# A change to a kernel

A Trainium2 kernel in Tile for eight cores. Each change is traced through the code before it is run; then its result is given, and at the end why.

## The inputs

From the reference program:

~~~python
kernel_name = 'mk_xattn_ffn_d1_seqx_r4_a83ddf'
~~~

The reference program's inputs, by name, type and shape, before any split over the cores:

~~~text
x: bfloat16 [8, 256, 256]
ctx_1024: bfloat16 [8, 120, 256]
L0_xattn_Wq: bfloat16 [256, 512]
L0_xattn_Wkv: bfloat16 [256, 1024]
L0_xattn_null_kv: bfloat16 [2, 64]
L0_xattn_ln_q_g: bfloat16 [512]
L0_xattn_ln_q_b: bfloat16 [512]
L0_xattn_ln_out_g: bfloat16 [512]
L0_xattn_ln_out_b: bfloat16 [512]
L0_xattn_Wout: bfloat16 [512, 256]
L0_ffn_norm_weight: bfloat16 [256]
L0_ffn_router_w: bfloat16 [8, 256]
L0_ffn_router_b: bfloat16 [8]
L0_ffn_fc1_w: bfloat16 [8, 1024, 256]
L0_ffn_fc1_b: bfloat16 [8, 1024]
L0_ffn_fc2_w: bfloat16 [8, 256, 1024]
L0_ffn_fc2_b: bfloat16 [8, 256]
~~~

## The kernel

This version passes the check below.

~~~python
from concourse import mybir
import concourse.bass as bass
A = mybir.AluOpType
F = mybir.ActivationFunctionType
AX = mybir.AxisListType
BF = mybir.dt.bfloat16
F32 = mybir.dt.float32
I32 = mybir.dt.int32
EPS = 1e-5
MESH = ("core_a", "core_b", "hbm")
GROUPS = [list(range(8))]
NIT = 6
def input_shard_spec():
    return {
        "x": (MESH, None, None),
        "ctx_1024": (MESH, None, None),
        "L0_ffn_fc1_w": (MESH, None, None),
        "L0_ffn_fc1_b": (MESH, None),
        "L0_ffn_fc2_w": (MESH, None, None),
        "L0_ffn_fc2_b": (MESH, None),
    }
def kernel(tc, ins, outs):
    nc = tc.nc
    with tc.sbuf_pool(name="sb", bufs=1) as sb, tc.psum_pool(name="pp", bufs=1) as pp, nc.allow_low_precision("exact small counts"):
        sh = {
            "pe": sb.tile([128, 256], F32, name="pe"),
            "pea": sb.tile([128, 8, 2], F32, name="pea"),
            "xa": sb.tile([128, 8, 512], BF, name="xa"),
            "slr": sb.tile([128, 8, 2], F32, name="slr"),
            "ya0": sb.tile([128, 8, 256], BF, name="ya0"),
            "ya1": sb.tile([128, 8, 256], BF, name="ya1"),
            **{f"fa{t}{q}": sb.tile([128, 8, 256], BF, name=f"fa{t}{q}") for t in range(2) for q in range(2)},
        }
        with tc.manual_schedule():
            with tc.collective(replica_groups=GROUPS, shared_outs=[t[:] for t in sh.values()], sems=len(sh)) as cc:
                build(tc, nc, sb, pp, ins, outs, sh, cc, dict(zip(sh, cc.sems)))
def build(tc, nc, sb, pp, ins, outs, sh, cc, sems):
    PE, V, S, G, D = nc.tensor, nc.vector, nc.scalar, nc.gpsimd, nc.sync
    x, ctx = ins["x"][0], ins["ctx_1024"][0]
    wq, wkv, nkv = ins["L0_xattn_Wq"], ins["L0_xattn_Wkv"], ins["L0_xattn_null_kv"]
    wout = ins["L0_xattn_Wout"]
    def sbt(name, shape, dt=BF):
        return sb.tile(shape, dt, name=name)
    def ps(bank, name, shape, dt=F32):
        return pp.tile(shape, dt, name=name, tag=f"bank{bank}")
    def mm(out, lhsT, rhs, start=True, stop=True):
        PE.matmul(out, lhsT, rhs, start=start, stop=stop)
    wqs = sbt("wqs", [128, 2, 512])
    S.dma_start(out=wqs[:], in_=wq[:, :].rearrange("(k p) f -> p k f", p=128))
    rowg = sbt("rowg", [4, 128])
    S.dma_start(out=rowg[:], in_=ins["L0_xattn_ln_out_g"][:].rearrange("(k p) -> k p", p=128))
    S.preload_act_table_set("natural_log_exp_and_others")
    xt = sbt("xt", [128, 2, 256])
    D.dma_start(out=xt[:], in_=x.rearrange("(t p) f -> p t f", p=128))
    cx = sbt("cx", [120, 256])
    D.dma_start(out=cx[:], in_=ctx)
    gqr = sbt("gqr", [128, 512])
    D.dma_start(out=gqr[:], in_=ins["L0_xattn_ln_q_g"][:].unsqueeze(0).to_broadcast([128, 512]))
    wo = sbt("wo", [128, 4, 256])
    D.dma_start(out=wo[:], in_=wout[:, :].rearrange("(k p) f -> p k f", p=128))
    wks = sbt("wks", [128, 2, 512])
    wvs = sbt("wvs", [128, 2, 512])
    D.dma_start(out=wks[:], in_=wkv[:, 0:512].rearrange("(k p) f -> p k f", p=128))
    nkr = sbt("nkr", [1, 2, 64])
    D.dma_start(out=nkr[:], in_=nkv[0:1, :].unsqueeze(1).to_broadcast([1, 2, 64]))
    bqr = sbt("bqr", [128, 512])
    D.dma_start(out=bqr[:], in_=ins["L0_xattn_ln_q_b"][:].unsqueeze(0).to_broadcast([128, 512]))
    D.dma_start(out=wvs[:], in_=wkv[:, 512:1024].rearrange("(k p) f -> p k f", p=128))
    vs = sbt("vs", [121, 8, 64])
    D.dma_start(out=vs[120:121, :, :], in_=nkv[1:2, :].unsqueeze(1).to_broadcast([1, 8, 64]))
    rbr = sbt("rbr", [128, 8])
    D.dma_start(out=rbr[:], in_=ins["L0_ffn_router_b"][:].unsqueeze(0).to_broadcast([128, 8]))
    f1 = sbt("f1", [128, 8, 256])
    D.dma_start(out=f1[:], in_=ins["L0_ffn_fc1_w"][0].rearrange("(k p) h -> p k h", p=128))
    f2 = sbt("f2", [128, 2, 1024])
    D.dma_start(out=f2[:], in_=ins["L0_ffn_fc2_w"][0].rearrange("(k p) f -> p k f", p=128))
    b1row = sbt("b1row", [4, 2, 128])
    D.dma_start(out=b1row[:], in_=ins["L0_ffn_fc1_b"][0].rearrange("(i a p) -> a i p", a=4, p=128))
    b2r = sbt("b2r", [128, 256])
    D.dma_start(out=b2r[:], in_=ins["L0_ffn_fc2_b"][:, :].to_broadcast([128, 256]))
    zb = sbt("zb", [128, 512])
    V.memset(zb[:], 0.0)
    def warm(k, n=256, bank=7):
        dm = ps(bank, "dm", [128, 512])
        for _ in range(k):
            mm(dm[:, 0:n], zb[:, 0:128], zb[:, 0:n])
    pi = sbt("pi", [128, 1], I32)
    G.iota(pi[:], pattern=[[0, 1]], base=0, channel_multiplier=1)
    jrow = sbt("jrow", [128, 16], F32)
    G.iota(jrow[:], pattern=[[1, 16]], base=0, channel_multiplier=0, allow_small_or_imprecise_dtypes=True)
    ones = sbt("ones", [128, 256])
    G.memset(ones[:], 1.0)
    ident = sbt("ident", [128, 128])
    G.affine_select(out=ident[:], in_=ones[:, 0:128], pattern=[[-1, 128]], compare_op=A.is_equal, fill=0.0, base=0, channel_multiplier=1)
    rows = sbt("rows", [8, 256])
    G.dma_start(out=rows[0:4, 0:128], in_=ins["L0_xattn_ln_out_b"][:].rearrange("(k p) -> k p", p=128))
    G.dma_start(out=rows[0:2, 128:256], in_=ins["L0_ffn_norm_weight"][:].rearrange("(k p) -> k p", p=128))
    rws = sbt("rws", [8, 256])
    G.dma_start(out=rws[:], in_=ins["L0_ffn_router_w"][:, :])
    epsc = sbt("epsc", [128, 2], F32)
    G.memset(epsc[:, 0:1], EPS)
    G.memset(epsc[:, 1:2], EPS * EPS)
    blk = sbt("blk", [128, 2])
    G.memset(blk[:], 0.0)
    G.memset(blk[0:64, 0:1], 0.125)
    G.memset(blk[64:128, 1:2], 0.125)
    onesf = sbt("onesf", [128, 128], F32)
    G.memset(onesf[:], 1.0)
    ctxbd = sbt("ctxbd", [128, 4, 128])
    G.memset(ctxbd[:], 0.0)
    ind = sbt("ind", [8, 4, 128])
    G.tensor_copy(ind[:].rearrange("h j (a d) -> h (j a) d", a=2), ident[0:8, 0:8].unsqueeze(2).to_broadcast([8, 8, 64]))
    ind4 = sbt("ind4", [4, 4, 128])
    pji = sbt("pji", [128, 1], I32)
    V.tensor_scalar(pji[:], pi[:], 15, None, A.bitwise_and)
    pf = sbt("pf", [128, 1], F32)
    V.tensor_copy(pf[:], pi[:])
    pj = sbt("pj", [128, 1], F32)
    V.tensor_copy(pj[:], pji[:])
    cid = sbt("cid", [128, 2], F32)
    V.tensor_scalar(cid[:, 0:1], pf[:], 1.0, None, A.add)
    V.tensor_scalar(cid[:, 1:2], pf[:], 129.0, None, A.add)
    mask16 = sbt("mask16", [128, 16])
    V.tensor_scalar(mask16[:], jrow[:], pj[:], None, A.is_equal)
    cst = sbt("cst", [128, NIT], F32)
    for i in range(NIT):
        st = 16.0 ** -(i + 1)
        sn = st / 16 if i + 1 < NIT else 0.0
        V.tensor_scalar(cst[:, i:i + 1], pj[:], sn - st, -st, A.mult, A.add)
    bas = sbt("bas", [128, NIT + 1], F32)
    V.tensor_scalar(bas[:, 0:1], pj[:], 1.0 / 16, None, A.mult)
    mc = sbt("mc", [128, NIT + 1], F32)
    V.memset(mc[:, 0:1], 0.0)
    warm(5, 512, 0)
    mvx = sbt("mvx", [128, 2, 2], F32)
    xc = [sbt(f"xc{t}", [128, 256]) for t in range(2)]
    st6 = [sbt(f"stx{t}", [128, 6], F32) for t in range(2)]
    for t in range(2):
        V.bn_stats(st6[t][:], xt[:, t, :])
    for t in range(2):
        V.bn_aggr(mvx[:, t, :], st6[t][:])
    for t in range(2):
        V.tensor_scalar(xc[t][:], xt[:, t, :], mvx[:, t, 0:1], None, A.subtract)
    wm = sbt("wm", [128, 2], F32)
    junk = sbt("junk", [128, 512])
    for k in range(2):
        S.activation(junk[:], wqs[:, k, :], F.Copy, scale=1.0 / 512, accum_out=wm[:, k:k + 1])
    pxT = ps(1, "pxT", [128, 2, 256], BF)
    for t in range(2):
        for h in range(2):
            PE.transpose(pxT[:, h, t * 128:(t + 1) * 128], xt[:, t, h * 128:(h + 1) * 128], ident[:])
    warm(1, 512, 0)
    prow = ps(2, "prow", [128, 32], BF)
    PE.transpose(prow[:, 0:4], rowg[:], ident[0:4, 0:4])
    pxc = ps(3, "pxc", [128, 2, 256], BF)
    for t in range(2):
        for h in range(2):
            PE.transpose(pxc[:, h, t * 128:(t + 1) * 128], xc[t][:, h * 128:(h + 1) * 128], ident[:])
    pcx = ps(4, "pcx", [128, 2, 120], BF)
    for k in range(2):
        PE.transpose(pcx[:, k, :], cx[:, k * 128:(k + 1) * 128], ident[0:120, 0:120])
    woT = sbt("woT", [128, 2, 512])
    def wo_t(bank, h):
        p = ps(bank, f"pwo{h}", [128, 512], BF)
        for j in range(4):
            PE.transpose(p[:, j * 128:(j + 1) * 128], wo[:, j, h * 128:(h + 1) * 128], ident[:])
        return p
    pwo0 = wo_t(5, 0)
    cxT = sbt("cxT", [128, 2, 120])
    xcT = [sbt(f"xcT{t}", [128, 2, 128]) for t in range(2)]
    xT = sbt("xT", [128, 2, 256])
    cols = sbt("cols", [128, 10], F32)
    wc = [sbt(f"wc{k}", [128, 512]) for k in range(2)]
    wcg = [sbt(f"wcg{k}", [128, 512]) for k in range(2)]
    epsq = sbt("epsq", [128, 2], F32)
    V.tensor_scalar(wc[0][:], wqs[:, 0, :], wm[:, 0:1], None, A.subtract)
    V.tensor_copy(xcT[0][:], pxc[:, :, 0:128])
    S.copy(xcT[1][:], pxc[:, :, 128:256])
    S.copy(cols[:, 0:4], prow[:, 0:4])
    V.tensor_scalar(wc[1][:], wqs[:, 1, :], wm[:, 1:2], None, A.subtract)
    V.tensor_copy(cxT[:], pcx[:])
    V.tensor_scalar(epsq[:], mvx[:, :, 1], EPS, EPS, A.add, A.mult)
    for k in range(2):
        V.tensor_tensor(wcg[k][:], wc[k][:], gqr[:], A.mult)
    q0 = [ps(6 + t, f"q0{t}", [128, 512]) for t in range(2)]
    for t in range(2):
        for k in range(2):
            mm(q0[t][:], xcT[t][:, k, :], wc[k][:], k == 0, k == 1)
    pwo1 = wo_t(3, 1)
    V.tensor_copy(woT[:, 0, :], pwo0[:])
    V.tensor_copy(woT[:, 1, :], pwo1[:])
    V.tensor_copy(xT[:], pxT[:])
    pk = ps(4, "pk", [128, 4, 128])
    nkf = nkr[:].rearrange("p a d -> p (a d)")
    for j in range(4):
        for k in range(2):
            mm(pk[:, j, 0:120], wks[:, k, j * 128:(j + 1) * 128], cxT[:, k, :], k == 0, k == 1)
    for j in range(4):
        mm(pk[:, j, 120:121], nkf, ones[0:1, 0:1])
    q1 = [ps((5, 0)[t], f"q1{t}", [128, 512]) for t in range(2)]
    for t in range(2):
        for k in range(2):
            mm(q1[t][:], xcT[t][:, k, :], wcg[k][:], k == 0, k == 1)
    gn = sbt("gn", [128, 8])
    dg = sbt("dg", [128, 4, 128])
    G.tensor_scalar(gn[:, 0:4], cols[:, 0:4], -1.0 / 512, None, A.mult)
    G.tensor_tensor(dg[:], ident[:].unsqueeze(1).to_broadcast([128, 4, 128]), cols[:, 0:4].unsqueeze(2).to_broadcast([128, 4, 128]), A.mult)
    G.tensor_copy(ind4[:], ident[0:4, 0:4].unsqueeze(2).to_broadcast([4, 4, 128]))
    PE.transpose(prow[:, 4:8], rows[0:4, 0:128], ident[0:4, 0:4])
    PE.transpose(prow[:, 8:10], rows[0:2, 128:256], ident[0:2, 0:2])
    for k in range(2):
        PE.transpose(prow[:, 16 + 8 * k:24 + 8 * k], rws[:, k * 128:(k + 1) * 128], ident[0:8, 0:8])
    pv = ps(3, "pv", [120, 512])
    for k in range(2):
        mm(pv[:], cxT[:, k, :], wvs[:, k, :], k == 0, k == 1)
    pwx = [ps(6, "pwx0", [128, 2, 256])]
    def project(j):
        o = pwx[j // 2][:, j % 2, :]
        for i in range(4):
            mm(o, gn[:, i:i + 1].to_broadcast([128, 128]), wo[:, i, :], i == 0, False)
        mm(o, dg[:, j, :], wo[:, j, :], False, True)
    project(0)
    project(1)
    ssq = sbt("ssq", [128, 2], F32)
    lnq = sbt("lnq", [128, 2], F32)
    aq = sbt("aq", [128, 2], F32)
    for t in range(2):
        S.activation(junk[:], q0[t][:], F.Square, accum_out=ssq[:, t:t + 1])
        S.activation(lnq[:, t:t + 1], ssq[:, t:t + 1], F.Ln, bias=epsq[:, t:t + 1], scale=1.0 / 512)
        S.activation(aq[:, t:t + 1], lnq[:, t:t + 1], F.Exp, scale=-0.5)
    u = [sbt(f"u{t}", [128, 8, 64], F32) for t in range(2)]
    mxq = [sbt(f"mxq{t}", [128, 8], F32) for t in range(2)]
    us = [sbt(f"us{t}", [128, 8, 64], F32) for t in range(2)]
    ex = [sbt(f"ex{t}", [128, 512]) for t in range(2)]
    exT = [sbt(f"exT{t}", [128, 4, 128]) for t in range(2)]
    nmk = sbt("nmk", [128, 4], F32)
    w1 = sbt("w1", [128, 2, 8], F32)
    w1hl = sbt("w1hl", [128, 2, 16])
    w1c = sbt("w1c", [128, 2, 8], F32)
    whl = sbt("whl", [128, 2, 16])
    wx = sbt("wx", [128, 4, 265])
    wlo = sbt("wlo", [128, 4, 8])
    ekT = sbt("ekT", [128, 4, 121])
    ek = sbt("ek", [121, 4, 128])
    pek = ps(7, "pek", [121, 4, 128], BF)
    for t in range(2):
        V.scalar_tensor_tensor(u[t][:].rearrange("p h d -> p (h d)"), q1[t][:], aq[:, t:t + 1], bqr[:], A.mult, A.add)
        if t == 0:
            V.tensor_reduce(nmk[:], pk[:, :, 0:121], AX.X, A.max, negate=True)
        V.tensor_reduce(mxq[t][:], u[t][:], AX.X, A.max)
    G.tensor_tensor(us[0][:], u[0][:], mxq[0][:].unsqueeze(2).to_broadcast([128, 8, 64]), A.subtract)
    S.copy(cols[:, 4:10], prow[:, 4:10])
    for k in range(2):
        S.activation(w1[:, k, :], prow[:, 16 + 8 * k:24 + 8 * k], F.Copy, scale=cols[:, 8 + k:9 + k])
    S.copy(vs[0:120, :, :].rearrange("p a b -> p (a b)"), pv[:])
    for j in range(4):
        S.activation(ekT[:, j, :], pk[:, j, 0:121], F.Exp, bias=nmk[:, j:j + 1])
        PE.transpose(pek[:, j, :], ekT[:, j, :], ident[:])
    G.tensor_copy(gn[:, 4:8], cols[:, 4:8])
    G.tensor_copy(w1hl[:, :, 0:8], w1[:])
    G.tensor_tensor(w1hl[:, :, 8:16], w1[:], w1hl[:, :, 0:8], A.subtract)
    G.memset(wx[:, :, 256:257], 1.0)
    S.copy(ek[:], pek[:])
    S.activation(ex[0][:], us[0][:].rearrange("p h d -> p (h d)"), F.Exp)
    pm = ps(2, "pm", [128, 8])
    for k in range(2):
        for c2 in range(2):
            mm(pm[:], ones[:, 0:128], w1hl[:, k, c2 * 8:(c2 + 1) * 8], k + c2 == 0, k + c2 == 2)
    V.scalar_tensor_tensor(w1c[:], pm[:].unsqueeze(1).to_broadcast([128, 2, 8]), -1.0 / 256, w1[:], A.mult, A.add)
    V.tensor_tensor(us[1][:], u[1][:], mxq[1][:].unsqueeze(2).to_broadcast([128, 8, 64]), A.subtract)
    G.tensor_copy(whl[:, :, 0:8], w1c[:])
    G.tensor_tensor(whl[:, :, 8:16], w1c[:], whl[:, :, 0:8], A.subtract)
    pbw = ps(5, "pbw", [128, 256])
    for j in range(4):
        mm(pbw[:], gn[:, 4 + j:5 + j].to_broadcast([128, 128]), wo[:, j, :], j == 0, j == 3)
    pcc = ps(1, "pcc", [128, 4, 128])
    vsf = vs[:].rearrange("p a b -> p (a b)")
    for j in range(4):
        mm(pcc[:, j, :], ek[:, j, :], vsf[:, j * 128:(j + 1) * 128])
    pks = ps(4, "pks", [128, 4])
    for j in range(4):
        mm(pks[:, j:j + 1], ek[:, j, :], ones[0:121, 0:1])
    pex = [None] * 2
    pex[0] = ps(0, "pex0", [128, 4, 128], BF)
    for j in range(4):
        PE.transpose(pex[0][:, j, :], ex[0][:, j * 128:(j + 1) * 128], ident[:])
    S.copy(exT[0][:], pex[0][:])
    S.activation(ex[1][:], us[1][:].rearrange("p h d -> p (h d)"), F.Exp)
    pZ = ps(7, "pZ", [128, 4, 8])
    for j in range(4):
        for h in range(2):
            for c2 in range(2):
                mm(pZ[:, j, :], woT[:, h, j * 128:(j + 1) * 128], whl[:, h, c2 * 8:(c2 + 1) * 8], h + c2 == 0, h + c2 == 2)
    Zs = sbt("Zs", [128, 4, 8], F32)
    Zhl = sbt("Zhl", [128, 2, 4, 8])
    gz = sbt("gz", [128, 4, 8], F32)
    pwx.append(ps(2, "pwx1", [128, 2, 256]))
    project(2)
    rks = sbt("rks", [128, 4], F32)
    V.reciprocal(rks[:], pks[:])
    for a in range(2):
        sl = slice(a * 64, (a + 1) * 64)
        V.tensor_tensor(ctxbd[sl, :, sl], pcc[sl, :, sl], rks[sl, :].unsqueeze(2).to_broadcast([64, 4, 64]), A.mult)
    pex[1] = ps(0, "pex1", [128, 4, 128], BF)
    for j in range(4):
        PE.transpose(pex[1][:, j, :], ex[1][:, j * 128:(j + 1) * 128], ident[:])
    S.copy(Zs[:], pZ[:])
    S.copy(wx[:, 0:2, 0:256], pwx[0][:])
    G.tensor_copy(Zhl[:, 0], Zs[:])
    G.tensor_tensor(Zhl[:, 1], Zs[:], Zhl[:, 0], A.subtract)
    G.tensor_tensor(gz[:], Zs[:], cols[:, 0:4].unsqueeze(2).to_broadcast([128, 4, 8]), A.mult)
    rden = [sbt(f"rden{t}", [128, 8]) for t in range(2)]
    rdT = [sbt(f"rdT{t}", [8, 128]) for t in range(2)]
    pnum, prd, prt, nums, pden = [None] * 2, [None] * 2, [None] * 2, [None] * 2, [None] * 2
    oT = [sbt(f"oT{t}", [128, 4, 128]) for t in range(2)]
    oq = [sbt(f"oq{t}", [128, 4, 128]) for t in range(2)]
    pm2 = ps(7, "pm2", [128, 8])
    for t in range(2):
        pden[t] = ps(4, f"pden{t}", [128, 8])
        for j in range(4):
            mm(pden[t][:, 2 * j:2 * j + 2], exT[t][:, j, :], blk[:])
        V.reciprocal(rden[t][:], pden[t][:])
        if t == 0:
            V.tensor_copy(exT[1][:], pex[1][:])
        pnum[t] = ps((3, 1)[t], f"pnum{t}", [128, 4, 128])
        for j in range(4):
            mm(pnum[t][:, j, :], ctxbd[:, j, :], exT[t][:, j, :])
        nums[t] = sbt(f"nums{t}", [128, 4, 128], F32)
        S.copy(nums[t][:], pnum[t][:])
        if t == 0:
            prt[0] = ps(0, "prt0", [8, 128], BF)
            PE.transpose(prt[0][:], rden[0][:], ident[:])
            V.tensor_copy(rdT[0][:], prt[0][:])
            for i in range(4):
                for c2 in range(2):
                    mm(pm2[:], gn[:, i:i + 1].to_broadcast([128, 128]), Zhl[:, c2, i, :], i + c2 == 0, i + c2 == 4)
    prt[1] = ps(4, "prt1", [8, 128], BF)
    PE.transpose(prt[1][:], rden[1][:], ident[:])
    V.tensor_copy(rdT[1][:], prt[1][:])
    project(3)
    for t in range(2):
        prd[t] = ps((6, 3)[t], f"prd{t}", [128, 4, 128])
        for j in range(4):
            mm(prd[t][:, j, :], ind[:, j, :], rdT[t][:])
    m2 = sbt("m2", [128, 8], F32)
    S.copy(m2[:], pm2[:])
    S.copy(wx[:, 2:4, 0:256], pwx[1][:])
    wxw = sbt("wxw", [128, 4, 8], F32)
    G.tensor_tensor(wxw[:], gz[:], m2[:].unsqueeze(1).to_broadcast([128, 4, 8]), A.add)
    G.tensor_copy(wx[:, :, 257:265], wxw[:])
    G.tensor_tensor(wlo[:], wxw[:], wx[:, :, 257:265], A.subtract)
    V.tensor_tensor(oT[0][:], nums[0][:], prd[0][:], A.mult)
    V.tensor_tensor(oT[1][:], nums[1][:], prd[1][:], A.mult)
    pxw = ps(7, "pxw", [128, 2, 8])
    for j in range(4):
        for c2 in range(2):
            mm(pxw[:], gn[:, 4 + j:5 + j].to_broadcast([128, 128]), Zhl[:, c2, j, :].unsqueeze(1).to_broadcast([128, 2, 8]), j + c2 == 0, False)
    for t in range(2):
        for h in range(2):
            for c2 in range(2):
                mm(pxw[:, t, :], xT[:, h, t * 128:(t + 1) * 128], whl[:, h, c2 * 8:(c2 + 1) * 8], False, t + h + c2 == 3)
    bw = sbt("bw", [128, 256], F32)
    xw = sbt("xw", [128, 2, 8], F32)
    S.copy(bw[:], pbw[:])
    for t in range(2):
        S.activation(oq[t][:], oT[t][:], F.Square)
    S.copy(xw[:], pxw[:])
    xb = sbt("xb", [128, 2, 256], F32)
    for t in range(2):
        G.tensor_tensor(xb[:, t, :], xt[:, t, :], bw[:], A.add)
    identf = sbt("identf", [128, 128], F32)
    G.affine_select(out=identf[:], in_=onesf[:], pattern=[[-1, 128]], compare_op=A.is_equal, fill=0.0, base=0, channel_multiplier=1)
    iotac = sbt("iotac", [128, 256])
    G.iota(iotac[:], pattern=[[1, 256]], base=1, channel_multiplier=0, allow_small_or_imprecise_dtypes=True)
    neg = sbt("neg", [128, 128])
    G.memset(neg[:], -1.0)
    tri0 = sbt("tri0", [128, 128])
    G.affine_select(out=tri0[:], in_=neg[:], pattern=[[-1, 128]], compare_op=A.is_gt, fill=0.0, base=0, channel_multiplier=1)
    tri = sbt("tri", [128, 128])
    G.affine_select(out=tri[:], in_=tri0[:], pattern=[[-1, 128]], compare_op=A.not_equal, fill=4096.0, base=0, channel_multiplier=1)
    wt = sbt("wt", [128, NIT, 16], F32)
    for i in range(NIT):
        G.memset(wt[:, i, :], 16.0 ** -(i + 1))
    x1 = [sbt(f"x1{t}", [128, 256], F32) for t in range(2)]
    mv1 = sbt("mv1", [128, 2, 2], F32)
    la = [sbt(f"la{t}", [128, 8], F32) for t in range(2)]
    lo_ = [sbt(f"lo{t}", [128, 8], F32) for t in range(2)]
    pr = [sbt(f"pr{t}", [128, 8], F32) for t in range(2)]
    pr16 = [sbt(f"pr16{t}", [128, 8, 16], F32) for t in range(2)]
    pra = sbt("pra", [128, 8, 2], F32)
    prb = sbt("prb", [128, 8, 2])
    xn = sbt("xn", [128, 2, 256])
    sm = [sbt(f"sm{t}", [128, 16], F32) for t in range(2)]
    s1 = [sbt(f"st1{t}", [128, 6], F32) for t in range(2)]
    py = []
    c = lambda t, k: sm[t][:, k:k + 1]
    for t in range(2):
        py.append(ps((0, 4)[t], f"py{t}", [128, 272]))
        for j in range(4):
            mm(py[t][:, 0:265], oT[t][:, j, :], wx[:, j, :], j == 0, False)
            mm(py[t][:, 257:265], oT[t][:, j, :], wlo[:, j, :], False, j == 3)
        for j in range(4):
            mm(py[t][:, 268:269], oq[t][:, j, :], ones[:, 0:1], j == 0, j == 3)
        V.tensor_scalar(c(t, 0), py[t][:, 256:257], 1.0 / 512, None, A.mult)
        V.tensor_tensor(c(t, 1), c(t, 0), c(t, 0), A.mult)
        V.scalar_tensor_tensor(c(t, 2), py[t][:, 268:269], 1.0 / 512, c(t, 1), A.mult, A.subtract)
        S.activation(c(t, 3), c(t, 2), F.Ln, bias=epsc[:, 0:1])
        S.activation(c(t, 4), c(t, 3), F.Exp, scale=-0.5)
    for t in range(2):
        V.scalar_tensor_tensor(x1[t][:], py[t][:, 0:256], c(t, 4), xb[:, t, :], A.mult, A.add)
        V.bn_stats(s1[t][:], x1[t][:])
        V.scalar_tensor_tensor(la[t][:], py[t][:, 257:265], c(t, 4), xw[:, t, :], A.mult, A.add)
        V.bn_aggr(mv1[:, t, :], s1[t][:])
        S.activation(c(t, 5), mv1[:, t, 1:2], F.Ln, scale=1.0 + EPS, bias=epsc[:, 1:2])
        S.activation(c(t, 6), c(t, 5), F.Exp, scale=-0.5)
    for t in range(2):
        V.scalar_tensor_tensor(lo_[t][:], la[t][:], c(t, 6), rbr[:], A.mult, A.add)
        V.tensor_reduce(c(t, 7), lo_[t][:], AX.X, A.max, negate=True)
        S.activation(pr[t][:], lo_[t][:], F.Exp, bias=c(t, 7), accum_out=c(t, 8))
    ppt = ps(3, "ppt", [128, 256])
    pT = sbt("pT", [128, 256], F32)
    for t in range(2):
        V.reciprocal(c(t, 9), c(t, 8))
        V.tensor_scalar(pr16[t][:], pr[t][:].unsqueeze(2).to_broadcast([128, 8, 16]), c(t, 9), None, A.mult)
        mm(ppt[:, t * 128:(t + 1) * 128], pr16[t][:].rearrange("p e c -> p (e c)"), identf[:])
        G.tensor_scalar(pra[:, :, t], pr[t][:], c(t, 9), None, A.mult)
    G.tensor_copy(prb[:], pra[:])
    S.copy(pT[:], ppt[:])
    S.preload_act_table_set("gelu_and_others")
    for t in range(2):
        V.tensor_scalar(xn[:, t, :], x1[t][:], mv1[:, t, 0:1], c(t, 6), A.subtract, A.mult)
    pe, pea, xa, slr = sh["pe"], sh["pea"], sh["xa"], sh["slr"]
    cc.remote_dma_broadcast_einops(pe[:], pT[:], remote_sem=sems["pe"], rearrange="R (S c) t -> S (R c) t")
    cc.remote_dma_broadcast_einops(pea[:], pra[:], remote_sem=sems["pea"], rearrange="R p S t -> S p R t")
    cc.remote_dma_broadcast_einops(xa[:], xn[:].rearrange("p t f -> p (t f)"), remote_sem=sems["xa"], repeat="R p f -> S p R f")
    f1T = sbt("f1T", [128, 2, 1024])
    f2T = sbt("f2T", [128, 8, 256])
    def f1t(h, pf1, ks):
        for k in ks:
            PE.transpose(pf1[:, k * 128:(k + 1) * 128], f1[:, k, h * 128:(h + 1) * 128], ident[:])
    def f2t(a, pf2, ks):
        for i in ks:
            k, h = divmod(i, 2)
            PE.transpose(pf2[:, k, h * 128:(h + 1) * 128], f2[:, h, (a * 4 + k) * 128:(a * 4 + k + 1) * 128], ident[:])
    pf1 = [ps(1 + h, f"pf1{h}", [128, 1024], BF) for h in range(2)]
    pf2 = [ps(5 + a, f"pf2{a}", [128, 4, 256], BF) for a in range(2)]
    f1t(0, pf1[0], range(8))
    S.activation(f1T[:, 0, :], pf1[0][:], F.Copy, scale=cols[:, 8:9])
    cc.wait_inc(sems["pe"], 16, acquire=[pe[:]])
    cnt = sbt("cnt", [128, NIT])
    j16 = sbt("j16", [128, 256])
    fill = [lambda: f1t(1, pf1[1], range(0, 8)),
            lambda: f2t(0, pf2[0], range(0, 8)),
            lambda: f2t(1, pf2[1], range(0, 8)),
            lambda: pbcs((0, 1)),
            lambda: pbcs((2, 3)),
            lambda: warm(3)]
    ph = [[None] * 2, [None] * 2]
    prs = [sbt(f"prs{g}", [128, 2, 2, 128]) for g in range(4)]
    def pbc(bank, g):
        p = ps(bank, f"ppb{g}", [128, 2, 2, 128])
        for i in range(4):
            e, t = 2 * g + i // 2, i % 2
            mm(p[:, i // 2, t, :], prb[:, e, t:t + 1].to_broadcast([128, 128]), ident[:])
        return p
    ppb = []
    def pbcs(gs):
        for g in gs:
            ppb.append(pbc((2, 5)[g % 2], g))
    for i in range(NIT):
        if i == 0:
            V.tensor_scalar(j16[:], pe[:], bas[:, 0:1], 0.0, A.is_ge, A.add, accum_out=cnt[:, 0:1])
        else:
            V.scalar_tensor_tensor(j16[:], pe[:], bas[:, i:i + 1], mc[:, i:i + 1].to_broadcast([128, 256]), A.subtract, A.is_ge, accum_out=cnt[:, i:i + 1])
        V.scalar_tensor_tensor(bas[:, i + 1:i + 2], bas[:, i:i + 1], mc[:, i:i + 1], cst[:, i:i + 1], A.add, A.add)
        pc = ps((0, 4)[i % 2], "pc", [128, 16])
        mm(pc[:], cnt[:, i:i + 1].to_broadcast([128, 128]), mask16[:])
        fill[i]()
        V.scalar_tensor_tensor(j16[:, 0:16], pc[:], 255.5, wt[:, i, :], A.is_ge, A.mult, accum_out=mc[:, i + 1:i + 2])
        if i == 0:
            S.activation(f1T[:, 1, :], pf1[1][:], F.Copy, scale=cols[:, 9:10])
        if i == 1:
            S.copy(f2T[:, 0:4, :], pf2[0][:])
        if i == 2:
            S.copy(f2T[:, 4:8, :], pf2[1][:])
        if i in (3, 4):
            for g in (2 * i - 6, 2 * i - 5):
                S.copy(prs[g][:], ppb[g][:])
    cc.wait_inc(sems["pea"], 16, acquire=[pea[:]])
    peaf = pea[:].rearrange("p b t -> p (b t)")
    sel = sbt("sel", [128, 16])
    V.scalar_tensor_tensor(sel[:], peaf, bas[:, NIT:NIT + 1], mc[:, NIT:NIT + 1].to_broadcast([128, 16]), A.subtract, A.is_ge)
    ptot = ps(3, "ptot", [128, 64])
    mm(ptot[:, 0:16], ones[:, 0:128], sel[:])
    mm(ptot[:, 16:32], tri[:], sel[:])
    scn = sbt("scn", [128, 16], F32)
    V.tensor_tensor_scan(scn[:], ones[:, 0:1].to_broadcast([128, 16]), ptot[:, 0:16], -4096.0, A.mult, A.add)
    slot = sbt("slot", [128, 8, 2], F32)
    slf = slot[:].rearrange("p b t -> p (b t)")
    V.tensor_tensor(slf, scn[:], ptot[:, 16:32], A.add)
    cc.remote_dma_broadcast_einops(slr[:], slot[:], remote_sem=sems["slr"], rearrange="R p S t -> S p R t")
    cc.wait_inc(sems["xa"], 16, acquire=[xa[:]])
    oh = [[sbt(f"oh{ct}{i}", [128, 128]) for i in range(16)] for ct in range(2)]
    pxe = [[ps(((0, 4), (2, 5))[ct][h], f"pxe{ct}{h}", [128, 128]) for h in range(2)] for ct in range(2)]
    xeT = [[sbt(f"xeT{ct}{h}", [128, 128]) for h in range(2)] for ct in range(2)]
    hT = [[sbt(f"hT{ct}{i}", [128, 4, 128]) for i in range(2)] for ct in range(2)]
    ye = [sbt(f"ye{ct}", [128, 256]) for ct in range(2)]
    slc = sbt("slc", [128, 8, 2])
    slb = [sbt(f"slb{g}", [128, 2, 2, 128]) for g in range(4)]
    st_ = [[sbt(f"st{ct}{g}", [128, 2, 2, 128]) for g in range(4)] for ct in range(2)]
    def gather(ct, tiles):
        for i in tiles:
            if i % 5 == 4:
                G.tensor_scalar(oh[ct][i][:], iotac[:, ct * 128:(ct + 1) * 128], slf[:, i:i + 1], None, A.is_equal)
        for i in tiles:
            if i % 5 != 4:
                V.tensor_scalar(oh[ct][i][:], iotac[:, ct * 128:(ct + 1) * 128], slf[:, i:i + 1], None, A.is_equal)
        for i in tiles:
            b, t = divmod(i, 2)
            for h in range(2):
                mm(pxe[ct][h][:], xa[:, b, t * 256 + h * 128:t * 256 + (h + 1) * 128], oh[ct][i][:], i == 0, i == 15)
        if tiles[-1] == 15:
            for h in range(2):
                S.copy(xeT[ct][h][:], pxe[ct][h][:])
    def bias1(ct, i):
        ph[ct][i] = ps((6, 1)[i], f"ph{ct}{i}", [128, 4, 128])
        mm(ph[ct][i][:].rearrange("p a t -> p (a t)"), b1row[:, i, :], ind4[:].rearrange("p a t -> p (a t)"), True, False)
    def fc1(ct):
        for i in range(2):
            if ct == 1:
                bias1(1, i)
            for a in range(4):
                k = 4 * i + a
                for h in range(2):
                    mm(ph[ct][i][:, a, :], f1T[:, h, k * 128:(k + 1) * 128], xeT[ct][h][:], False, a + h == 4)
            S.activation(hT[ct][i][:], ph[ct][i][:], F.Gelu)
    def fc2(ct):
        py2 = ps((0, 4)[ct], f"py2{ct}", [128, 256])
        for k in range(8):
            mm(py2[:], hT[ct][k // 4][:, k % 4, :], f2T[:, k, :], k == 0, k == 7)
        V.tensor_tensor(ye[ct][:], py2[:], b2r[:], A.add)
        ya = sh[f"ya{ct}"]
        cc.remote_dma_broadcast_einops(ya[:], ye[ct][:], remote_sem=sems[f"ya{ct}"], repeat="R p f -> S p R f")
    def bcast(g):
        pb = ps((7, 3)[g % 2], f"pb{g}", [128, 2, 2, 128])
        for i in range(4):
            e, t = 2 * g + i // 2, i % 2
            mm(pb[:, i // 2, t, :], slc[:, e, t:t + 1].to_broadcast([128, 128]), ident[:])
        S.copy(slb[g][:], pb[:])
    def onehot(g, ct):
        V.scalar_tensor_tensor(st_[ct][g][:], slb[g][:], cid[:, ct:ct + 1], prs[g][:], A.is_equal, A.mult)
    bias1(0, 0)
    bias1(0, 1)
    gather(0, range(0, 8))
    cc.wait_inc(sems["slr"], 16, acquire=[slr[:]])
    V.scalar_tensor_tensor(slc[:], slr[:], 256.5, slr[:], A.is_lt, A.mult)
    bcast(0)
    gather(0, range(8, 16))
    bcast(1)
    gather(1, range(0, 8))
    onehot(0, 0)
    onehot(1, 0)
    fc1(0)
    bcast(2)
    gather(1, range(8, 16))
    bcast(3)
    fc2(0)
    fc1(1)
    onehot(2, 0)
    onehot(3, 0)
    onehot(0, 1)
    fc2(1)
    for g in range(1, 4):
        onehot(g, 1)
    ws = sbt("ws", [128, 8, 2], F32)
    wsel = sbt("wsel", [128, 8, 2], F32)
    gsum = sbt("gsum", [128, 2], F32)
    rg = sbt("rg", [128, 2], F32)
    V.tensor_scalar(ws[:], slc[:], 0.5, None, A.is_gt)
    V.tensor_tensor(wsel[:], ws[:], prb[:], A.mult)
    for t in range(2):
        V.tensor_reduce(gsum[:, t:t + 1], wsel[:, :, t], AX.X, A.add)
    V.tensor_scalar(gsum[:], gsum[:], 1e-9, None, A.max)
    V.reciprocal(rg[:], gsum[:])
    pz = [ps((2, 5)[t], f"pz{t}", [128, 256]) for t in range(2)]
    fo = [sbt(f"fo{t}", [128, 256]) for t in range(2)]
    for ct in range(2):
        ya = sh[f"ya{ct}"]
        cc.wait_inc(sems[f"ya{ct}"], 16, acquire=[ya[:]])
        for t in range(2):
            for e in range(8):
                mm(pz[t][:], st_[ct][e // 2][:, e % 2, t, :], ya[:, e, :], ct + e == 0, ct == 1 and e == 7)
    for t in range(2):
        V.scalar_tensor_tensor(fo[t][:], pz[t][:], rg[:, t:t + 1], x1[t][:], A.mult, A.add)
        for q in range(2):
            fa, sl = sh[f"fa{t}{q}"], slice(q * 64, (q + 1) * 64)
            cc.remote_dma_broadcast_einops(fa[sl, :, :], fo[t][sl, :], remote_sem=sems[f"fa{t}{q}"], repeat="R p f -> S p R f")
    for t in range(2):
        for q in range(2):
            fa, sl = sh[f"fa{t}{q}"], slice(q * 64, (q + 1) * 64)
            cc.wait_inc(sems[f"fa{t}{q}"], 16, acquire=[fa[sl, :, :]])
            (S if q else D).dma_start(out=outs[0][:, t * 128 + q * 64:t * 128 + (q + 1) * 64, :].rearrange("b p f -> p b f"), in_=fa[sl, :, :])
~~~

## The check

Each version is built for the chip and then run in the instruction-level simulator with its race detector on. The run must end, and the outputs must be finite and agree with the reference within bounds. A version can fail by a data race, a semaphore race, a deadlock, NaN or inf, wrong values, a read of memory that it has not written, or a refusal by the build. The simulator fills memory that was never written with NaN and refuses most reads of bytes that still belong to an earlier tile. Tile gives a tile its slot at its first write; tiles of one tag take their slots in the order in which the code first writes them, while other ready work may be reordered; a deadlock over slots is found when the kernel is built. The race detector takes semaphore waits and drains, with what follows from them, as order. Queue order serves between TensorE's matmuls and transposes, except in the row-tile case below; on another engine it does not order a compute instruction's write after an earlier compute instruction's read, whatever the distance. It also counts as data races, when nothing orders them, two engines on one PSUM bank and 32-partition quadrant, reads included; two matmuls from different row tiles of one tiling mode into one bank and quadrant; and two Pool instructions in which different Q7 cores both read or both write the same 16 partitions, the cores being counted from each operand's start partition. A wait on an engine's compute instruction covers its earlier compute instructions. Most reads of SBUF or PSUM bytes last written under another tensor's name are refused, padding included.

## Change 1, to the kernel above

~~~diff
--- before.py
+++ after.py
@@ -54,10 +54,10 @@
     D.dma_start(out=xt[:], in_=x.rearrange("(t p) f -> p t f", p=128))
     cx = sbt("cx", [120, 256])
     D.dma_start(out=cx[:], in_=ctx)
+    wo = sbt("wo", [128, 4, 256])
+    D.dma_start(out=wo[:], in_=wout[:, :].rearrange("(k p) f -> p k f", p=128))
     gqr = sbt("gqr", [128, 512])
     D.dma_start(out=gqr[:], in_=ins["L0_xattn_ln_q_g"][:].unsqueeze(0).to_broadcast([128, 512]))
-    wo = sbt("wo", [128, 4, 256])
-    D.dma_start(out=wo[:], in_=wout[:, :].rearrange("(k p) f -> p k f", p=128))
     wks = sbt("wks", [128, 2, 512])
     wvs = sbt("wvs", [128, 2, 512])
     D.dma_start(out=wks[:], in_=wkv[:, 0:512].rearrange("(k p) f -> p k f", p=128))
@@ -165,7 +165,7 @@
         for j in range(4):
             PE.transpose(p[:, j * 128:(j + 1) * 128], wo[:, j, h * 128:(h + 1) * 128], ident[:])
         return p
-    pwo0 = wo_t(5, 0)
+    pwo0 = wo_t(0, 0)
     cxT = sbt("cxT", [128, 2, 120])
     xcT = [sbt(f"xcT{t}", [128, 2, 128]) for t in range(2)]
     xT = sbt("xT", [128, 2, 256])
@@ -177,6 +177,7 @@
     V.tensor_copy(xcT[0][:], pxc[:, :, 0:128])
     S.copy(xcT[1][:], pxc[:, :, 128:256])
     S.copy(cols[:, 0:4], prow[:, 0:4])
+    S.copy(woT[:, 0, :], pwo0[:])
     V.tensor_scalar(wc[1][:], wqs[:, 1, :], wm[:, 1:2], None, A.subtract)
     V.tensor_copy(cxT[:], pcx[:])
     V.tensor_scalar(epsq[:], mvx[:, :, 1], EPS, EPS, A.add, A.mult)
@@ -186,10 +187,14 @@
     for t in range(2):
         for k in range(2):
             mm(q0[t][:], xcT[t][:, k, :], wc[k][:], k == 0, k == 1)
+    q1 = [ps((5, 0)[t], f"q1{t}", [128, 512]) for t in range(2)]
+    V.tensor_copy(xT[:], pxT[:])
+    def q1mm(t):
+        for k in range(2):
+            mm(q1[t][:], xcT[t][:, k, :], wcg[k][:], k == 0, k == 1)
+    q1mm(0)
     pwo1 = wo_t(3, 1)
-    V.tensor_copy(woT[:, 0, :], pwo0[:])
     V.tensor_copy(woT[:, 1, :], pwo1[:])
-    V.tensor_copy(xT[:], pxT[:])
     pk = ps(4, "pk", [128, 4, 128])
     nkf = nkr[:].rearrange("p a d -> p (a d)")
     for j in range(4):
@@ -197,15 +202,13 @@
             mm(pk[:, j, 0:120], wks[:, k, j * 128:(j + 1) * 128], cxT[:, k, :], k == 0, k == 1)
     for j in range(4):
         mm(pk[:, j, 120:121], nkf, ones[0:1, 0:1])
-    q1 = [ps((5, 0)[t], f"q1{t}", [128, 512]) for t in range(2)]
-    for t in range(2):
-        for k in range(2):
-            mm(q1[t][:], xcT[t][:, k, :], wcg[k][:], k == 0, k == 1)
+    q1mm(1)
     gn = sbt("gn", [128, 8])
-    dg = sbt("dg", [128, 4, 128])
+    gw = sbt("gw", [128, 4, 256], F32)
+    mg = sbt("mg", [128, 256], F32)
     G.tensor_scalar(gn[:, 0:4], cols[:, 0:4], -1.0 / 512, None, A.mult)
-    G.tensor_tensor(dg[:], ident[:].unsqueeze(1).to_broadcast([128, 4, 128]), cols[:, 0:4].unsqueeze(2).to_broadcast([128, 4, 128]), A.mult)
-    G.tensor_copy(ind4[:], ident[0:4, 0:4].unsqueeze(2).to_broadcast([4, 4, 128]))
+    for a in range(2):
+        G.tensor_tensor(gw[:, 2 * a:2 * a + 2, :], wo[:, 2 * a:2 * a + 2, :], cols[:, 2 * a:2 * a + 2].unsqueeze(2).to_broadcast([128, 2, 256]), A.mult)
     PE.transpose(prow[:, 4:8], rows[0:4, 0:128], ident[0:4, 0:4])
     PE.transpose(prow[:, 8:10], rows[0:2, 128:256], ident[0:2, 0:2])
     for k in range(2):
@@ -213,14 +216,11 @@
     pv = ps(3, "pv", [120, 512])
     for k in range(2):
         mm(pv[:], cxT[:, k, :], wvs[:, k, :], k == 0, k == 1)
-    pwx = [ps(6, "pwx0", [128, 2, 256])]
-    def project(j):
-        o = pwx[j // 2][:, j % 2, :]
-        for i in range(4):
-            mm(o, gn[:, i:i + 1].to_broadcast([128, 128]), wo[:, i, :], i == 0, False)
-        mm(o, dg[:, j, :], wo[:, j, :], False, True)
-    project(0)
-    project(1)
+    pmg = ps(6, "pmg", [128, 256])
+    for i in range(4):
+        mm(pmg[:], gn[:, i:i + 1].to_broadcast([128, 128]), wo[:, i, :], i == 0, i == 3)
+    def project(a):
+        G.tensor_tensor(wx[:, 2 * a:2 * a + 2, 0:256], gw[:, 2 * a:2 * a + 2, :], mg[:].unsqueeze(1).to_broadcast([128, 2, 256]), A.add)
     ssq = sbt("ssq", [128, 2], F32)
     lnq = sbt("lnq", [128, 2], F32)
     aq = sbt("aq", [128, 2], F32)
@@ -248,11 +248,12 @@
         if t == 0:
             V.tensor_reduce(nmk[:], pk[:, :, 0:121], AX.X, A.max, negate=True)
         V.tensor_reduce(mxq[t][:], u[t][:], AX.X, A.max)
+    project(0)
     G.tensor_tensor(us[0][:], u[0][:], mxq[0][:].unsqueeze(2).to_broadcast([128, 8, 64]), A.subtract)
+    S.copy(mg[:], pmg[:])
     S.copy(cols[:, 4:10], prow[:, 4:10])
     for k in range(2):
         S.activation(w1[:, k, :], prow[:, 16 + 8 * k:24 + 8 * k], F.Copy, scale=cols[:, 8 + k:9 + k])
-    S.copy(vs[0:120, :, :].rearrange("p a b -> p (a b)"), pv[:])
     for j in range(4):
         S.activation(ekT[:, j, :], pk[:, j, 0:121], F.Exp, bias=nmk[:, j:j + 1])
         PE.transpose(pek[:, j, :], ekT[:, j, :], ident[:])
@@ -260,6 +261,8 @@
     G.tensor_copy(w1hl[:, :, 0:8], w1[:])
     G.tensor_tensor(w1hl[:, :, 8:16], w1[:], w1hl[:, :, 0:8], A.subtract)
     G.memset(wx[:, :, 256:257], 1.0)
+    project(1)
+    S.copy(vs[0:120, :, :].rearrange("p a b -> p (a b)"), pv[:])
     S.copy(ek[:], pek[:])
     S.activation(ex[0][:], us[0][:].rearrange("p h d -> p (h d)"), F.Exp)
     pm = ps(2, "pm", [128, 8])
@@ -294,8 +297,6 @@
     Zs = sbt("Zs", [128, 4, 8], F32)
     Zhl = sbt("Zhl", [128, 2, 4, 8])
     gz = sbt("gz", [128, 4, 8], F32)
-    pwx.append(ps(2, "pwx1", [128, 2, 256]))
-    project(2)
     rks = sbt("rks", [128, 4], F32)
     V.reciprocal(rks[:], pks[:])
     for a in range(2):
@@ -305,7 +306,6 @@
     for j in range(4):
         PE.transpose(pex[1][:, j, :], ex[1][:, j * 128:(j + 1) * 128], ident[:])
     S.copy(Zs[:], pZ[:])
-    S.copy(wx[:, 0:2, 0:256], pwx[0][:])
     G.tensor_copy(Zhl[:, 0], Zs[:])
     G.tensor_tensor(Zhl[:, 1], Zs[:], Zhl[:, 0], A.subtract)
     G.tensor_tensor(gz[:], Zs[:], cols[:, 0:4].unsqueeze(2).to_broadcast([128, 4, 8]), A.mult)
@@ -315,36 +315,39 @@
     oT = [sbt(f"oT{t}", [128, 4, 128]) for t in range(2)]
     oq = [sbt(f"oq{t}", [128, 4, 128]) for t in range(2)]
     pm2 = ps(7, "pm2", [128, 8])
-    for t in range(2):
-        pden[t] = ps(4, f"pden{t}", [128, 8])
+    def den(t):
+        pden[t] = ps((4, 0)[t], f"pden{t}", [128, 8])
         for j in range(4):
             mm(pden[t][:, 2 * j:2 * j + 2], exT[t][:, j, :], blk[:])
         V.reciprocal(rden[t][:], pden[t][:])
-        if t == 0:
-            V.tensor_copy(exT[1][:], pex[1][:])
+    def num(t):
         pnum[t] = ps((3, 1)[t], f"pnum{t}", [128, 4, 128])
         for j in range(4):
             mm(pnum[t][:, j, :], ctxbd[:, j, :], exT[t][:, j, :])
         nums[t] = sbt(f"nums{t}", [128, 4, 128], F32)
         S.copy(nums[t][:], pnum[t][:])
-        if t == 0:
-            prt[0] = ps(0, "prt0", [8, 128], BF)
-            PE.transpose(prt[0][:], rden[0][:], ident[:])
-            V.tensor_copy(rdT[0][:], prt[0][:])
-            for i in range(4):
-                for c2 in range(2):
-                    mm(pm2[:], gn[:, i:i + 1].to_broadcast([128, 128]), Zhl[:, c2, i, :], i + c2 == 0, i + c2 == 4)
-    prt[1] = ps(4, "prt1", [8, 128], BF)
-    PE.transpose(prt[1][:], rden[1][:], ident[:])
-    V.tensor_copy(rdT[1][:], prt[1][:])
-    project(3)
-    for t in range(2):
+    def rdt(t):
+        prt[t] = ps((4, 0)[t], f"prt{t}", [8, 128], BF)
+        PE.transpose(prt[t][:], rden[t][:], ident[:])
+        V.tensor_copy(rdT[t][:], prt[t][:])
+    def rdx(t):
         prd[t] = ps((6, 3)[t], f"prd{t}", [128, 4, 128])
         for j in range(4):
             mm(prd[t][:, j, :], ind[:, j, :], rdT[t][:])
+    den(0)
+    num(0)
+    V.tensor_copy(exT[1][:], pex[1][:])
+    rdt(0)
+    den(1)
+    num(1)
+    for i in range(4):
+        for c2 in range(2):
+            mm(pm2[:], gn[:, i:i + 1].to_broadcast([128, 128]), Zhl[:, c2, i, :], i + c2 == 0, i + c2 == 4)
+    rdx(0)
+    rdt(1)
+    rdx(1)
     m2 = sbt("m2", [128, 8], F32)
     S.copy(m2[:], pm2[:])
-    S.copy(wx[:, 2:4, 0:256], pwx[1][:])
     wxw = sbt("wxw", [128, 4, 8], F32)
     G.tensor_tensor(wxw[:], gz[:], m2[:].unsqueeze(1).to_broadcast([128, 4, 8]), A.add)
     G.tensor_copy(wx[:, :, 257:265], wxw[:])
@@ -370,6 +373,7 @@
         G.tensor_tensor(xb[:, t, :], xt[:, t, :], bw[:], A.add)
     identf = sbt("identf", [128, 128], F32)
     G.affine_select(out=identf[:], in_=onesf[:], pattern=[[-1, 128]], compare_op=A.is_equal, fill=0.0, base=0, channel_multiplier=1)
+    G.tensor_copy(ind4[:], ident[0:4, 0:4].unsqueeze(2).to_broadcast([4, 4, 128]))
     iotac = sbt("iotac", [128, 256])
     G.iota(iotac[:], pattern=[[1, 256]], base=1, channel_multiplier=0, allow_small_or_imprecise_dtypes=True)
     neg = sbt("neg", [128, 128])
@@ -401,18 +405,27 @@
             mm(py[t][:, 257:265], oT[t][:, j, :], wlo[:, j, :], False, j == 3)
         for j in range(4):
             mm(py[t][:, 268:269], oq[t][:, j, :], ones[:, 0:1], j == 0, j == 3)
+    def var0(t):
         V.tensor_scalar(c(t, 0), py[t][:, 256:257], 1.0 / 512, None, A.mult)
         V.tensor_tensor(c(t, 1), c(t, 0), c(t, 0), A.mult)
         V.scalar_tensor_tensor(c(t, 2), py[t][:, 268:269], 1.0 / 512, c(t, 1), A.mult, A.subtract)
         S.activation(c(t, 3), c(t, 2), F.Ln, bias=epsc[:, 0:1])
         S.activation(c(t, 4), c(t, 3), F.Exp, scale=-0.5)
-    for t in range(2):
+    def res(t):
         V.scalar_tensor_tensor(x1[t][:], py[t][:, 0:256], c(t, 4), xb[:, t, :], A.mult, A.add)
+    def stat(t):
         V.bn_stats(s1[t][:], x1[t][:])
         V.scalar_tensor_tensor(la[t][:], py[t][:, 257:265], c(t, 4), xw[:, t, :], A.mult, A.add)
         V.bn_aggr(mv1[:, t, :], s1[t][:])
         S.activation(c(t, 5), mv1[:, t, 1:2], F.Ln, scale=1.0 + EPS, bias=epsc[:, 1:2])
         S.activation(c(t, 6), c(t, 5), F.Exp, scale=-0.5)
+    var0(0)
+    res(0)
+    var0(1)
+    stat(0)
+    res(1)
+    stat(1)
+    warm(6, 512)
     for t in range(2):
         V.scalar_tensor_tensor(lo_[t][:], la[t][:], c(t, 6), rbr[:], A.mult, A.add)
         V.tensor_reduce(c(t, 7), lo_[t][:], AX.X, A.max, negate=True)
@@ -501,8 +514,8 @@
     cc.remote_dma_broadcast_einops(slr[:], slot[:], remote_sem=sems["slr"], rearrange="R p S t -> S p R t")
     cc.wait_inc(sems["xa"], 16, acquire=[xa[:]])
     oh = [[sbt(f"oh{ct}{i}", [128, 128]) for i in range(16)] for ct in range(2)]
-    pxe = [[ps(((0, 4), (2, 5))[ct][h], f"pxe{ct}{h}", [128, 128]) for h in range(2)] for ct in range(2)]
-    xeT = [[sbt(f"xeT{ct}{h}", [128, 128]) for h in range(2)] for ct in range(2)]
+    pxe = [ps((0, 2)[ct], f"pxe{ct}", [128, 2, 128]) for ct in range(2)]
+    xeT = [sbt(f"xeT{ct}", [128, 2, 128]) for ct in range(2)]
     hT = [[sbt(f"hT{ct}{i}", [128, 4, 128]) for i in range(2)] for ct in range(2)]
     ye = [sbt(f"ye{ct}", [128, 256]) for ct in range(2)]
     slc = sbt("slc", [128, 8, 2])
@@ -518,24 +531,21 @@
         for i in tiles:
             b, t = divmod(i, 2)
             for h in range(2):
-                mm(pxe[ct][h][:], xa[:, b, t * 256 + h * 128:t * 256 + (h + 1) * 128], oh[ct][i][:], i == 0, i == 15)
+                mm(pxe[ct][:, h, :], xa[:, b, t * 256 + h * 128:t * 256 + (h + 1) * 128], oh[ct][i][:], False, i + h == 16)
         if tiles[-1] == 15:
-            for h in range(2):
-                S.copy(xeT[ct][h][:], pxe[ct][h][:])
+            S.copy(xeT[ct][:], pxe[ct][:])
     def bias1(ct, i):
-        ph[ct][i] = ps((6, 1)[i], f"ph{ct}{i}", [128, 4, 128])
+        ph[ct][i] = ps(((6, 1), (4, 5))[ct][i], f"ph{ct}{i}", [128, 4, 128])
         mm(ph[ct][i][:].rearrange("p a t -> p (a t)"), b1row[:, i, :], ind4[:].rearrange("p a t -> p (a t)"), True, False)
     def fc1(ct):
         for i in range(2):
-            if ct == 1:
-                bias1(1, i)
             for a in range(4):
                 k = 4 * i + a
                 for h in range(2):
-                    mm(ph[ct][i][:, a, :], f1T[:, h, k * 128:(k + 1) * 128], xeT[ct][h][:], False, a + h == 4)
+                    mm(ph[ct][i][:, a, :], f1T[:, h, k * 128:(k + 1) * 128], xeT[ct][:, h, :], False, a + h == 4)
             S.activation(hT[ct][i][:], ph[ct][i][:], F.Gelu)
     def fc2(ct):
-        py2 = ps((0, 4)[ct], f"py2{ct}", [128, 256])
+        py2 = ps((0, 2)[ct], f"py2{ct}", [128, 256])
         for k in range(8):
             mm(py2[:], hT[ct][k // 4][:, k % 4, :], f2T[:, k, :], k == 0, k == 7)
         V.tensor_tensor(ye[ct][:], py2[:], b2r[:], A.add)
@@ -549,8 +559,12 @@
         S.copy(slb[g][:], pb[:])
     def onehot(g, ct):
         V.scalar_tensor_tensor(st_[ct][g][:], slb[g][:], cid[:, ct:ct + 1], prs[g][:], A.is_equal, A.mult)
+    mm(pxe[0][:].rearrange("p a t -> p (a t)"), zb[0:1, 0:128], zb[0:1, 0:256], True, False)
     bias1(0, 0)
     bias1(0, 1)
+    mm(pxe[1][:].rearrange("p a t -> p (a t)"), zb[0:1, 0:128], zb[0:1, 0:256], True, False)
+    bias1(1, 0)
+    bias1(1, 1)
     gather(0, range(0, 8))
     cc.wait_inc(sems["slr"], 16, acquire=[slr[:]])
     V.scalar_tensor_tensor(slc[:], slr[:], 256.5, slr[:], A.is_lt, A.mult)
@@ -559,19 +573,19 @@
     bcast(1)
     gather(1, range(0, 8))
     onehot(0, 0)
-    onehot(1, 0)
     fc1(0)
-    bcast(2)
     gather(1, range(8, 16))
-    bcast(3)
     fc2(0)
     fc1(1)
-    onehot(2, 0)
-    onehot(3, 0)
+    onehot(1, 0)
     onehot(0, 1)
+    onehot(1, 1)
     fc2(1)
-    for g in range(1, 4):
-        onehot(g, 1)
+    bcast(2)
+    bcast(3)
+    for ct in range(2):
+        for g in (2, 3):
+            onehot(g, ct)
     ws = sbt("ws", [128, 8, 2], F32)
     wsel = sbt("wsel", [128, 8, 2], F32)
     gsum = sbt("gsum", [128, 2], F32)
@@ -582,14 +596,19 @@
         V.tensor_reduce(gsum[:, t:t + 1], wsel[:, :, t], AX.X, A.add)
     V.tensor_scalar(gsum[:], gsum[:], 1e-9, None, A.max)
     V.reciprocal(rg[:], gsum[:])
-    pz = [ps((2, 5)[t], f"pz{t}", [128, 256]) for t in range(2)]
+    pz = [ps((6, 1)[t], f"pz{t}", [128, 256]) for t in range(2)]
     fo = [sbt(f"fo{t}", [128, 256]) for t in range(2)]
+    def combine(ct, t, es):
+        for e in es:
+            mm(pz[t][:], st_[ct][e // 2][:, e % 2, t, :], sh[f"ya{ct}"][:, e, :], ct + e == 0, ct == 1 and e == 7)
     for ct in range(2):
         ya = sh[f"ya{ct}"]
         cc.wait_inc(sems[f"ya{ct}"], 16, acquire=[ya[:]])
         for t in range(2):
-            for e in range(8):
-                mm(pz[t][:], st_[ct][e // 2][:, e % 2, t, :], ya[:, e, :], ct + e == 0, ct == 1 and e == 7)
+            combine(ct, t, range(8)) if ct else combine(0, t, range(4))
+        if ct == 0:
+            for t in range(2):
+                combine(0, t, range(4, 8))
     for t in range(2):
         V.scalar_tensor_tensor(fo[t][:], pz[t][:], rg[:, t:t + 1], x1[t][:], A.mult, A.add)
         for q in range(2):
~~~

### Trace

1. The diff, hunk by hunk.
 - The `wo` load moves ahead of `gqr` on the sync queue.
 - `pwo0` moves from bank 5 to bank 0, and `S.copy(woT[:, 0, :], pwo0[:])` replaces the vector copy.
 - `q1mm(0)` (bank 5) moves ahead of `pwo1`; `q1mm(1)` (bank 0) follows `pk`.
 - `dg` goes. `gw` [128,4,256] F32 and `mg` [128,256] F32 come, and the `ind4` copy moves later.
 - `pwx0`/`pwx1` go. `pmg` takes bank 6, and `project(a)` becomes a Pool add of `gw` and `mg` into `wx`.
 - `project(0)`, `S.copy(mg[:], pmg[:])`, `project(1)` and the `vs` copy are placed around the softmax code.
 - The denominator loop becomes `den`, `num`, `rdt`, `rdx` on banks 4/0, 3/1, 4/0, 6/3.
 - The variance loop becomes `var0`, `res`, `stat`, with `warm(6, 512)` on bank 7.
 - `pxe` becomes one [128,2,128] tile per `ct` in banks 0 and 2, opened by a zero matmul; `ph1*` goes to banks 4 and 5, `py2` to 0 and 2.
 - `onehot`/`bcast` are reordered; `pz` goes to banks 6 and 1; `combine` splits the sums.

2. Is `wo` still complete before its uses? The load only moves earlier and has the same tile name, so the transposes and `gw` wait for its DMA as dependencies on `wo`. Closed.

3. Bank 0 at the start: `warm(5, 512, 0)` and `warm(1, 512, 0)` write `dm`, then `pwo0` is [128,512] BF, 1024 bytes, within one bank. Its reader `S.copy(woT[:, 0, :], pwo0[:])` stands before `q1mm(1)`, the first write of `q1[1]` in bank 0. Does Scalar wait on anything later on TensorE there? Its earlier copies read `pxc` and `prow`, both written before. No cycle. Bank 5 is now first used by `q1[0]`, so `q1mm(0)` needs only `xcT[0]` and `wcg`. `pwo1` in bank 3 waits for `pxc`'s two readers, already issued. Closed.

4. Bank 6: `q0[0]` is read by the Square of `ssq`. `pmg` takes the bank after that read. Its four matmuls run `i = 0` with start, 1 and 2 with neither, 3 with stop, reading `gn[:, i:i + 1]`, written by `G.tensor_scalar(gn[:, 0:4], ...)`. The output is 256 fp32, 1024 bytes. Scalar reaches the Square without needing `pmg`, so the wait ends.

5. Is the algebra the same? The removed form gave wo·g plus the sum over i of (−g/512)·wo. Now `gw` = wo·g, `pmg` = the same sum, and `project` adds them. Indices: `a = 0` covers j 0 and 1, `a = 1` covers 2 and 3. Shapes [128,2,256] match. All `project` operands are in SBUF, legal for Pool, which cannot reach PSUM (the Trainium skill, PSUM page); this is why `pmg` needs the copy to `mg`.

6. Who writes `mg` before `project` reads it? `mg = sbt("mg", [128, 256], F32)` only names the tile. The only writer in the program is `S.copy(mg[:], pmg[:])`. The first reader is in `project(0)`: `mg[:].unsqueeze(1).to_broadcast([128, 2, 256])`. The order of the lines after the change is:
 - the loop over `t` with `u`, `nmk`, `mxq`;
 - `project(0)`;
 - `G.tensor_tensor(us[0][:], ...)`;
 - `S.copy(mg[:], pmg[:])`.
 So the Pool read is traced before the write.

7. Can the scheduling turn this round? Dependencies are tracked from the access history in program order: when `project(0)` is traced, `mg` has no writer, so there is no read-after-write edge. The later `S.copy` gets a write-after-read edge to `project(0)`, which holds the copy behind the read. The order read-then-write is therefore enforced. Nothing else fills `mg`: no memset and no DMA. `project(1)` stands after the copy and would get the right data. The first read covers all 256 columns on 128 partitions, all unwritten. The tile gets a slot only at a first write, so at the read it has none of its own data. This is a fault on every schedule.

8. `den`/`rdt`: bank 4 holds `pks`, `pden0`, `prt0` in turn, each read by `V.reciprocal` or `V.tensor_copy` before the next. Bank 0 holds `pex1`, read by `V.tensor_copy(exT[1][:], pex[1][:])`, which stands before `den(1)`; then `pden1`, `prt1`. `rdx(0)` in bank 6 follows the read of `pmg`; `rdx(1)` in bank 3 follows `num(0)`'s copy. Closed.

9. `ind4` is written on Pool after `identf`, long before `bias1(0, 0)`. `warm(6, 512)` takes bank 7 after `pxw`, whose reader `S.copy(xw[:], pxw[:])` is earlier. The variance reorder keeps each `c(t, k)` written before use: `var0(0)`, `res(0)`, `var0(1)`, `stat(0)`, `res(1)`, `stat(1)`. Closed.

10. `pxe`: both halves share a bank. The opening zero matmul covers 256 columns with start, then all gather matmuls use start False, so they accumulate onto zeros and no second start clears the bits of the other half. The stop falls on `i + h == 16`, i = 15, h = 1, the last. Banks 0 and 4 end `pc` at i = 4 and i = 5; banks 2 and 5 end with `ppb2` and `ppb3`, copied to `prs`. `py2` (0, 2) follows the `xeT` copies; `pz` (6, 1) follows the Gelu reads of `ph0*`.

11. `combine`: for `ct = 0`, e 0 to 3 for both t, then 4 to 7; start only at e = 0 of `ct = 0`, stop at e = 7 of `ct = 1`. The two tiles are in separate banks. `onehot(2, 0)` and `onehot(3, 0)` are traced before these uses. Closed.

12. Weighing: the banks, flags and reorderings of the second half close. The fault is `project(0)`, which reads all of `mg` before its only writer. It is certain and needs no race. If the bytes were read as they stand, they would be NaN fill or another tile's, and would spread into `wx`; but the read of unwritten memory is itself the first thing met. The forecast is a failure by a read of memory never written, with a refusal at build or NaN as lesser possibilities.

Verdict before the run: it reads memory that it has not written, or goes out of bounds (chance of passing: 3 in 100).

### Result

The version read memory that it had not written, or went out of bounds.

~~~text
concourse.bass_interp.WorkerFailure: Worker process crashed during simulation: 1 (exit code 1), 2 (exit code 1), 3 (exit code 1), 4 (exit code 1), 5 (exit code 1), 6 (exit code 1), 7 (exit code 1), 8 (exit code 1)
Worker 1 raised RuntimeError: Attempt to read data for sbuf tensor mg_297 (id: 73) accessed memory that's uninitialized
(The other workers' errors are in this exception's `raised`, and on stderr.)
~~~

## Trying a fix

Step 6 found this fault: the tensor `mg_297` of the message is the tile `mg`, first read in `project(0)`. A repair must trace its only writer before that read. Raising the copy, unlike lowering `project(0)`, leaves every engine's queue order as the change set it. `project(1)` already follows the copy.

~~~diff
--- before.py
+++ after.py
@@ -249,7 +249,7 @@
             V.tensor_reduce(nmk[:], pk[:, :, 0:121], AX.X, A.max, negate=True)
         V.tensor_reduce(mxq[t][:], u[t][:], AX.X, A.max)
+    S.copy(mg[:], pmg[:])
     project(0)
     G.tensor_tensor(us[0][:], u[0][:], mxq[0][:].unsqueeze(2).to_broadcast([128, 8, 64]), A.subtract)
-    S.copy(mg[:], pmg[:])
     S.copy(cols[:, 4:10], prow[:, 4:10])
     for k in range(2):
~~~

The copy now writes all 256 columns of `mg` first, and `project(0)` gets a read-after-write dependency on it. Pool now waits for Scalar, Scalar for the `pmg` matmuls, and those for the Square of `q0[0]` and for `gn`, both earlier in their queues, so no cycle forms. No tile or bank is added. The crash may have hidden a fault in the later bank moves or the shared `pxe` bank, but their orders and flags close on a recount. Chance of passing: 88 in 100.

The patched version passed the check.

The run confirms that tracing the copy first lets the version pass; the patched version was not run on a chip. The patch cures the fault and keeps every part of the change. It gives up little: the Pool subtraction into `us[0]` now stands behind an add that waits for Scalar and `pmg`. Lowering `project(0)` below the copy should also mend it and take that wait off the subtraction, though this was not run.

## Why change 1 failed

The deciding rule is the check's stated refusal to read memory that was never written. Tile takes dependencies from the access history in code order, so a read traced first has no producer to wait for. Before the change, `S.copy(wx[:, 0:2, 0:256], pwx[0][:])` took the finished sum straight from PSUM, after the matmuls that wrote it. A chip would be harmed too, though this was not run: stale SBUF bytes would enter `wx` and then `py`.

The trace in hindsight. Step 7 decided it, on the order of writer and reader set out in step 6, and both hold. The doubt in step 12 between a build refusal, NaN and an unwritten read is settled: the simulator refused the read. The patched version's pass agrees with steps 8 to 11, which found no fault in the later banks, flags and reorderings, though no run tested those hunks alone.

To carry over. When a change adds a tile or moves its writer or reader in Tile code, check that writes of all the bytes a read takes stand above that read, because Tile will order a later write behind that read, not before it.
